# A change to a kernel

A Trainium2 kernel in raw Bass. Each change is traced through the code before it is run; then its result is given, and at the end why.

## The inputs

The reference program's inputs, by name, type and shape:

~~~text
x: float32 [3125, 128]
src: int32 [100000]
dst: int32 [100000]
edge_attr_32: float32 [100000, 32]
edge_type_8: int32 [100000]
edge_weight: float32 [100000]
L0_gnn_weight: float32 [128, 128]
L0_gnn_bias: float32 [128]
L0_gnn_bn_gamma: float32 [128]
L0_gnn_bn_beta: float32 [128]
L1_gnn_weight: float32 [8, 128, 128]
L2_gnn_att: float32 [8, 32]
L3_gnn_Wq: float32 [128, 128]
L3_gnn_bq: float32 [128]
L3_gnn_Wk: float32 [128, 128]
L3_gnn_bk: float32 [128]
L3_gnn_Wv: float32 [128, 128]
L3_gnn_bv: float32 [128]
L3_gnn_We: float32 [32, 8]
L3_gnn_be: float32 [8]
L3_gnn_Wo: float32 [128, 128]
L3_gnn_bo: float32 [128]
~~~

## The kernel

This version passes the check below. Parts that the changes do not touch are left out, as marked.

~~~python
import concourse.bass as bass
from concourse import mybir
from contextlib import ExitStack
F32 = mybir.dt.float32
BF16 = mybir.dt.bfloat16
I32 = mybir.dt.int32
ALU = mybir.AluOpType
ACT = mybir.ActivationFunctionType
AXX = mybir.AxisListType.X
ENG = mybir.EngineType
P = 128
N = 3125
F = 128
E = 100000
EF = 32
NREL = 8
HEADS = 8
HD = F // HEADS
NB = -(-N // P)
NBX = NB + 1
# ... lines 21 to 24 left out
EC = E // EP
REC = 16
D_, S_, T_, W_, POS_, EE_ = 0, 1, 2, 3, 4, 8
# ... lines 28 to 31 left out
HALF = 8
# ... lines 33 to 46 left out
MSG = F + 1
# ... lines 48 to 61 left out
AHEAD = 3
# ... lines 63 to 74 left out
P_CUT = 100
HALVES_A = -(-(P_CUT * EC // P + NB - 1) // HALF)
HALVES_B = -(-((E - P_CUT * EC) // P + NB) // HALF)
TM_A, TM_B = HALVES_A * HALF, HALVES_B * HALF
TM = TM_A + TM_B
NQ_A = -(-(P_CUT * EC // P + NB) // QUAD)
# ... lines 81 to 100 left out
SIDE = tuple(t - (QUAD if t // QUAD in DENSE else 0) for t in range(32, T_REAL - 24, 56))
DENSE_TILES = tuple(QUAD * q + j for q in DENSE for j in range(QUAD))
DENSE_HOTS, WORK_MASKS = 6, 2
# ... lines 104 to 109 stand in the diff
assert P_CUT * EC % P == 0 and HALVES_A % 2 == 0 and sorted(ORDER) == list(range(NQ_FULL)) and B_COL >= BODIES * 5
assert EP * EC == E and EC % (2 * ATT * ATT_BUFS) == 0 and NB % 2 == 1 and T * REC * 4 <= 56 * 1024
assert SPAN * 2 * F + QUAD * F + 2 * QUAD * HEADS <= T * REC and SPAN * (F + 1) + AHEAD * HALF + (TURNED + HOTS) * QUAD * F + STAGES * QUAD * (F + 1) <= T * REC and ROUNDS * SPAN == T and RING % 2 == RING % AHEAD == 0
assert BODY * HEADS == P and CHUNKS == 3
assert not set(SIDE) & set(DENSE_TILES) and DENSE_STEP > max(DENSE_REL)
assert SPAN * F + NB * F + (DENSE_HOTS // 2 + WORK_MASKS) * QUAD * P <= T * REC and NB * F // 2 <= NBX * (F + HEADS) - 2 * T
def gnn(nc, a, out):
    ctx = ExitStack()
    with ctx:
        def sb(name, shape, dt=F32):
            return ctx.enter_context(nc.sbuf_tensor(name, shape, dt))
        def sem(name):
            return ctx.enter_context(nc.semaphore(name))
        def dram(name, shape, dt=F32):
            return nc.dram_tensor(name, shape, dt, kind="Internal").ap()
        rec = dram("rec", [P * EC, REC])
        rec2 = dram("rec2", [P * EC, REC])
        msgs_all = dram("msgs", [2 * PLACES, MSG])
        msgs = msgs_all[0:PLACES, :]
        turned_all = dram("turned_all", [NQ_FULL, P, QUAD * P])
        late_msgs = dram("late_msgs", [NQ_B, P, QUAD * MSG])
# ... lines 131 to 135 left out
        work = sb("work", [P, T * REC])
        scores = sb("scores", [P, T * HEADS])
        flags = sb("flags", [P, CE + 1], BF16)
        X = sb("X", [P, NB, F])
        nodes = sb("nodes", [P, NBX, F])
        acc = sb("acc", [P, NBX, F + HEADS])
        arena = sb("arena", [P, AHEAD * HALF * P + 5 * T])
# ... lines 143 to 151 left out
        node_no = sb("node_no", [P, 1])
        ones = sb("ones", [P, P])
        lower = sb("lower", [P, P])
# ... lines 155 to 160 stand in the diff
        s_dst = sb("s_dst", [P, NBX, HEADS])
        we_blk = sb("we_blk", [P, QUAD * HEADS])
        be = sb("be", [P, HEADS])
# ... lines 164 to 170 left out
        col = sb("col", [P, 8, NB])
        stats = sb("stats", [P, NB, 6])
        cum = sb("cum", [P, 2, 28])
# ... lines 174 to 203 left out
        N_OH = AHEAD * HALF * P
        onehot = arena[:, 0:N_OH].rearrange("p (a b c) -> p a b c", a=AHEAD, c=P)
        fields = arena[:, N_OH:N_OH + 5 * T].rearrange("p (a t) -> p a t", a=5)
        onehot_t = onehot[:, 2, :, :].rearrange("p (a b) c -> p a b c", b=QUAD)
        flat_acc_0 = acc[:, :, :].rearrange("p b f -> p (b f)")
# ... lines 209 to 215 stand in the diff
        msg_seq = work[:, seq0:seq0 + SPAN * MSG].rearrange("p (i s f) -> p i s f", i=RING, f=MSG)
        group_rows = [work[:, c * P * REC:(c + 1) * P * REC] for c in range(TC - 1)] + [
            attr[:, :, :, :].rearrange("p a b c -> p (a b c)")[:, 0:P * REC]]
        src_lo = flags[:, 0:2 * T].bitcast(F32)
        src_lo_b = flags[:, 2 * T:2 * T + 2 * TM_B].bitcast(F32)
        src_f = fields[:, 1, :]
        weight = fields[:, 3, :]
        src_local = work[:, SPAN * MSG:SPAN * MSG + AHEAD * HALF]
        oht0 = SPAN * MSG + AHEAD * HALF
        onehot_tq = work[:, oht0:oht0 + TURNED * QUAD * P].rearrange("p (r q c) -> p r q c", q=QUAD, c=P)
        ohq0 = oht0 + TURNED * QUAD * P
        onehot_q = work[:, ohq0:ohq0 + HOTS * QUAD * P].rearrange("p (r q c) -> p r q c", q=QUAD, c=P)
        stage0 = ohq0 + HOTS * QUAD * P
        stage = work[:, stage0:stage0 + STAGES * QUAD * MSG].rearrange("p (r s w) -> p r s w", r=STAGES, w=MSG)
# ... lines 230 to 232 left out
        row_ring = work[:, 0:SPAN * F].rearrange("p (s w) -> p s w", w=F)
        dense0 = SPAN * F
        half = NB * F // 2
        node_parts = [part.bitcast(BF16).rearrange("p (b f) -> p b f", f=F) for part in (
            work[:, dense0:dense0 + half], work[:, dense0 + half:dense0 + 2 * half],
            acc[:, :, :].rearrange("p b f -> p (b f)")[:, 2 * T:2 * T + half])]
        dense0 += 2 * half
        dense_hot = work[:, dense0:dense0 + DENSE_HOTS * QUAD * P // 2].bitcast(BF16)\
            .rearrange("p (r e) -> p r e", e=QUAD * P)
        dense0 += DENSE_HOTS * QUAD * P // 2
        dense_mask = [work[:, dense0 + r * QUAD * P:dense0 + (r + 1) * QUAD * P] for r in range(WORK_MASKS)] + [
            arena[:, r * QUAD * P:(r + 1) * QUAD * P] for r in range(NREL - WORK_MASKS)]
        flat_nodes = nodes[:, :, :].rearrange("p b f -> p (b f)")
        dense_key = flat_nodes[:, 0:2 * QUAD * P].rearrange("p (r e) -> p r e", e=QUAD * P).bitcast(I32)
        dense_src, dense_rel = (flat_nodes[:, i * QUAD * P:(i + 1) * QUAD * P] for i in (2, 3))
        gat_ring = work[:, 0:SPAN * (F + HEADS)].rearrange("p (s w) -> p s w", w=F + HEADS)
        kv_ring = work[:, 0:SPAN * 2 * F].rearrange("p (s w) -> p s w", w=2 * F)
        prod = work[:, SPAN * 2 * F:SPAN * 2 * F + QUAD * F]
        raw0 = SPAN * 2 * F + QUAD * F
        raws = work[:, raw0:raw0 + 2 * QUAD * HEADS].rearrange("p (a w) -> p a w", a=2)
        span_oh = arena[:, 0:SPAN * P].rearrange("p (q j c) -> p q j c", j=QUAD, c=P)
        spare = SPAN * P
        seg_a = arena[:, spare:spare + P]
        seg_b = arena[:, spare + P:spare + 2 * P]
        turned = arena[0:HEADS, spare + 2 * P:spare + 3 * P]
        sc_ring = arena[:, spare + 3 * P:spare + 6 * P].rearrange("p (c w) -> p c w", c=CHUNKS)
        spare += 6 * P
        ends_sel = arena[:, spare:spare + 2 * BODY].rearrange("p (a t) -> p a t", a=2)
        ends_in = arena[0:HEADS, spare + 2 * BODY:spare + 4 * BODY].rearrange("p (a t) -> p a t", a=2)
        carry = arena[0:HEADS, spare + 4 * BODY:spare + 6 * BODY + 1]
        carry_col = arena[:, spare + 6 * BODY + 2:spare + 6 * BODY + 4]
        rescale = arena[0:HEADS, spare + 6 * BODY + 4:spare + 6 * BODY + 7]
# ... lines 265 to 276 left out
        scan_in = [onehot[:, 0, 4 * i:4 * i + 4, :] for i in range(2)]
        scan_id = [onehot[:, 1, 4 * i:4 * i + 4, :] for i in range(2)]
        ids_row = [onehot[0:HEADS, 2, :, :].rearrange("p a b -> p (a b)")[:, 0:T],
                   onehot[0:HEADS, 0, :, :].rearrange("p a b -> p (a b)")[:, 0:T]]
        same_row = [onehot[0:HEADS, 1, :, :].rearrange("p a b -> p (a b)")[:, 0:T],
                    flat_acc_0[0:HEADS, T:2 * T]]
        rel_oh = arena[:, N_OH:N_OH + REL_BUFS * QUAD * P].rearrange("p (q j c) -> p q j c", j=QUAD, c=P)
        spare_bank = banks[:, 7, :]
        beside = bn[:, :, :].rearrange("p (s a) f -> p s (a f)", s=2)
        rel_stage = work[:, NB * F:NB * F + TABS * NREL * F].rearrange("p (r w) -> p r w", r=TABS)
        rows_t = arena[:, 0:NB * F].rearrange("p (b f) -> p b f", f=F)
        scan_den = work[:, 4 * NB * F:4 * NB * F + NB * HEADS].rearrange("p (b h) -> p b h", h=HEADS)
        kv_stage = work[:, 2 * NB * F:4 * NB * F].rearrange("p (b w) -> p b w", w=2 * F)
        h4T = work[:, 2 * NB * F:2 * NB * F + 2 * QUAD * P].rearrange("p (r q c) -> p r q c", r=2, c=P)
        dst_i = scores[:, 0:EC].bitcast(I32)
# ... lines 292 to 294 left out
        key = scores[:, 4 * EC:5 * EC]
        hit = scores[:, 5 * EC:6 * EC]
        cnt = scores[:, 6 * EC:7 * EC]
        key_i = scores[:, 7 * EC:8 * EC].bitcast(I32)
        zeros = onehot[:, :, :, :].rearrange("p a b c -> p (a b c)")[:, 0:EC]
        place = onehot[:, :, :, :].rearrange("p a b c -> p (a b c)")[:, EC:2 * EC]
        flat_acc = acc[:, :, :].rearrange("p b f -> p (b f)")
# ... lines 302 to 307 stand in the diff
        sort_rec = acc[:, :, :].rearrange("p b f -> p (b f)")[:, EC:EC + HALF * REC].rearrange(
            "p (c w) -> p c w", w=REC)
        dst_id = acc[:, :, :].rearrange("p b f -> p (b f)")[:, 0:T]
        map_tmp = onehot[:, :, :, :].rearrange("p a b c -> p (a b c)")[:, 0:T]
        map_tmp2 = onehot[:, :, :, :].rearrange("p a b c -> p (a b c)")[:, T:2 * T]
# ... lines 313 to 317 left out
        def bc(ap, n):
            return ap.rearrange("p (k o) -> p k o", o=1).to_broadcast([ap.shape[0], ap.shape[1], n])
# ... lines 320 to 327 left out
        edges_in = sem("edges_in")
        first_in = sem("first_in")
        consts_in = sem("consts_in")
        x_in = sem("x_in")
        nxt_in = sem("nxt_in")
# ... lines 333 to 339 stand in the diff
        attr_t = sem("attr_t")
        attr_t_sb = sem("attr_t_sb")
        attr_mm = sem("attr_mm")
# ... lines 343 to 411 left out
        h_t = sem("h_t")
# ... lines 413 to 481 left out
        early, late = range(NB // 2), slice(NB // 2, NB)
# ... lines 483 to 528 left out
        def _(sp):
# ... lines 530 to 551 left out
            sp.dma_start(rec.rearrange("(p c) w -> p (c w)", c=EC), work[:, 0:EC * REC]).then_inc(rec_out, 16)
# ... lines 553 to 555 left out
            with sp.If(unsorted):
                sp.wait_ge(so_pass, 1)
                sp.dma_start(work[:, 0:EC * REC], rec2.rearrange("(p c) w -> p (c w)", c=EC)).then_inc(so_in, 16)
# ... lines 559 to 608 left out
            def load_half(first, h):
                sp.dma_start(msg_seq[:, h, :, :].rearrange("p s w -> p (s w)"),
                             msgs_p[:, bass.ds(first * MSG, HALF * MSG)]).then_inc(msg_in[h], 16)
# ... lines 612 to 618 left out
            def scatter_beside(a):
                i, k = divmod(a - SIDE_L0_FROM, SIDE_STEPS)
                if k == 0 and 0 <= i < len(SIDE_L0):
# ... lines 622 to 625 left out
                    sp.dma_start(beside[:, i % 2, 0:MSG], msg_ring[:, SIDE_L0[i] % SPAN, :]).then_inc(apart_in[i % 2], 16)
                i, k = divmod(a - SIDE_L0_FROM - 1, SIDE_STEPS)
                if 0 <= i < len(SIDE_L0):
# ... lines 629 to 635 left out
                    for j in range(SIDE_ROWS):
                        row = SIDE_ROWS * k + j
                        sp.dma_start(msgs_all[bass.ds(side_regs["rows"][SIDE_ROWS * (k % 2) + j], 1), :],
                                     beside[row:row + 1, i % 2, 0:MSG]).then_inc(apart_out[i % 2], 16)
# ... lines 640 to 724 left out
            sp.dma_start(out[0:half * P, :].rearrange("(b p) f -> p b f", p=P), X[:, 0:half, :])\
                .then_inc(out_done, 16)
            sp.wait_ge(h_out, 5 * NB)
            sp.dma_start(out[half * P:(NB - 1) * P, :].rearrange("(b p) f -> p b f", p=P), X[:, half:NB - 1, :])\
                .then_inc(out_done, 16)
            sp.dma_start(out[(NB - 1) * P:N, :], X[0:NLAST, NB - 1, :]).then_inc(out_done, 16)
            sp.wait_ge(out_done, 48)
        @block.gpsimd
        def _(pool):
            nc.gpsimd.memset(ident_w[:], 0.0).then_inc(iota_set, 1)
            nc.gpsimd.memset(lower[:], 1.0).then_inc(iota_set, 1)
            nc.gpsimd.memset(head_mask[:], 1.0).then_inc(iota_set, 1)
            nc.gpsimd.iota(iota_i[:], pattern=[[1, P]], base=0, channel_multiplier=0).then_inc(iota_set, 1)
            nc.gpsimd.iota(node_no_i[:], pattern=[[1, 1]], base=0, channel_multiplier=1).then_inc(iota_set, 1)
            nc.gpsimd.iota(tile_no_i, pattern=[[1, T]], base=0, channel_multiplier=0).then_inc(iota_set, 1)
# ... lines 740 to 745 left out
            nc.gpsimd.affine_select(out=head_mask[:], in_=head_mask[:], compare_op=ALU.is_ge, fill=0.0, base=0,
                                    pattern=[[-HD, HEADS]], channel_multiplier=1).then_inc(iota_set, 1)
            pool.wait_ge(iota_set, 9)
            nc.gpsimd.affine_select(out=head_mask[:], in_=head_mask[:], compare_op=ALU.is_ge, fill=0.0,
                                    base=HD - 1, pattern=[[HD, HEADS]], channel_multiplier=-1)\
# ... lines 751 to 760 stand in the diff
                nc.gpsimd.indirect_dma_start(
                    msgs, bass.IndirectOffsetOnAxis(ap=gap_i[:, 0, b:b + 1], axis=0),
                    bn[:, :, :].rearrange("p a f -> p (a f)")[:, 0:MSG], None,
# ... lines 764 to 766 left out
            with pool.If(unsorted):
                pool.wait_ge(rec_out, 16)
                for n, target in enumerate((rec2, rec)):
                    pool.wait_ge(so_place, n + 1)
                    c0, s0 = n * 2 * (EC // HALF), n * 16 * HALF * (EC // HALF)
                    with pool.Fori(0, EC // HALF) as g:
                        nc.gpsimd.tensor_copy(sort_rec, recs[:, bass.ds(g * HALF, HALF), :]).then_inc(so_copy, 1)
# ... lines 774 to 838 left out
        def _(act):
            act.dma_start(X[:, 0:NB - 1, :], a["x"][0:(NB - 1) * P, :].rearrange("(b p) f -> p b f", p=P))\
                .then_inc(x_in, 16)
            act.wait_ge(pads_set, 2)
            for rows in (slice(0, NLAST16), slice(NLAST16, NLAST)):
                act.dma_start(X[rows, NB - 1, :], a["x"][(NB - 1) * P:N, :][rows, :]).then_inc(x_in, 16)
# ... lines 845 to 848 left out
            def load(dst, src):
                act.dma_start(dst, src).then_inc(consts_in, 16)
            def load_consts():
                load(w_rel[:], a["L1_gnn_weight"].rearrange("r i o -> i r o"))
                for i, n in enumerate(("Wq", "Wk", "Wv")):
                    load(wqkv[:, i, :], a["L3_gnn_" + n])
                load(wo[:], a["L3_gnn_Wo"])
                for i, n in enumerate(("L0_gnn_bias", "L0_gnn_bn_gamma", "L0_gnn_bn_beta",
                                       "L3_gnn_bq", "L3_gnn_bk", "L3_gnn_bv", "L3_gnn_bo")):
                    load(vecs[:, i, :], a[n].rearrange("(o n) -> o n", o=1).to_broadcast([P, F]))
                load(be[:], a["L3_gnn_be"].rearrange("(o n) -> o n", o=1).to_broadcast([P, HEADS]))
                for h in range(HEADS):
                    for i in range(2):
                        load(att_col[HD * h:HD * (h + 1), i:i + 1],
                             a["L2_gnn_att"][h, HD * i:HD * (i + 1)].rearrange("(n o) -> n o", o=1))
            def squares(at):
                for i in range(2):
                    act.wait_ge(centred, at + i + 1)
                    nc.scalar.activation(H2[:, nodes_part(i), :], H[:, nodes_part(i), :], ACT.Square)\
                        .then_inc(squared, 1)
            def std(n):
                act.wait_ge(ln_var, at_ln[n - 1] + 1)
                nc.scalar.activation(col[:, 4, :], col[:, 3, :], ACT.Sqrt).then_inc(ln_sd, 1)
            def part_rows(n, i, bs, to):
                act.wait_ge(ln_var, at_ln[n] + i + 1)
                nc.scalar.activation(col[:, 4, bs], col[:, 3, bs], ACT.Sqrt).then_inc(ln_sd, 1)
                act.wait_ge(ln_rs, at_ln[n] + i + 1)
                return [lambda b=b: nc.scalar.activation(to(b), X[:, b, :], ACT.Relu, bias=col[:, 6, b:b + 1],
                                                         scale=col[:, 5, b:b + 1]).then_inc(h_blk, 1)
                        for b in range(bs.start, bs.stop)]
            def norm(n, b):
# ... lines 880 to 886 stand in the diff
                nc.scalar.activation(hT[:, b % 2, :], psT[:, b % 2, 0, :], ACT.Copy).then_inc(h_t_sb, 1)
            def soft_out(n, ex):
                ph = f"{n}"
                def apart(q):
                    if q >= QUADS:
                        act.wait_ge(agg, at_agg[ph] + QUAD * (q + 1 - QUADS))
                    for t in range(QUAD * q, QUAD * q + QUAD):
                        ins = nc.scalar.activation(span_oh[:, q % QUADS, t % QUAD, :], iota[:, :], ACT.Abs,
                                                   bias=dst_local[:, t:t + 1], scale=-1.0)
                    ins.then_inc(apart_rdy, 1)
                def together(q):
                    act.wait_ge(apart_rdy, (n - 1) * NQ_FULL + q + 1)
                    nc.scalar.activation(span_oh[:, q % QUADS, :, :], span_oh[:, q % QUADS, :, :], ACT.Relu,
                                         bias=ones[:, 0:1], scale=-1.0).then_inc(oh_rdy, 1)
                def body(i, k, q, linking):
                    done = at_chunk[ph] + i
                    if linking and k == 3:
                        act.wait_ge(diff_turned, done)
                        nc.scalar.activation(ex((i - 1) % CHUNKS),
                                             link_bank[:, 64:64 + P].rearrange("p (t h) -> p t h", h=HEADS),
                                             ACT.Exp, scale=-1.0).then_inc(ex_rdy, 1)
# ... lines 908 to 919 left out
                    if linking and k == 2:
                        act.wait_ge(diff_rdy, done)
                        nc.scalar.activation(rescale[:, 1:2], rescale[:, 0:1], ACT.Exp, scale=-1.0)\
                            .then_inc(rescale_exp, 1)
                for q in range(3):
                    apart(q)
                    together(q)
                steps(body)
# ... lines 928 to 934 stand in the diff
                              zero_rows[:, 0:(top - first) * MSG]).then_inc(tail_out, 16)
            transpose_out(0, 0)
            for b in range(NB):
# ... lines 938 to 944 stand in the diff
                if not isinstance(g, int) or i >= 2:
                    act.wait_ge(attr_mm, g * ATT_STEPS + (i - 1))
                nc.scalar.activation(onehot_t[:, i % 2, :, 0:EP], psT[:, i % 2, :, 0:EP], ACT.Copy)\
                    .then_inc(attr_t_sb, 1)
            def biases_out(g, i):
                act.wait_ge(attr_mm, g * ATT_STEPS + (i + 1))
                nc.scalar.activation(recs[0:EP, bass.ds(g * (ATT_STEPS * ATT) + i * ATT, ATT), EE_:EE_ + HEADS],
                                     psG[0:EP, i % 2, 0, :].rearrange("p (c h) -> p c h", h=HEADS), ACT.Copy)\
                    .then_inc(bias_put, 1)
# ... lines 954 to 959 stand in the diff
                field_out(nc.scalar.copy, act, s)
            for q in range(NQ_FULL):
                act.wait_ge(tr_done, q + 1)
# ... lines 963 to 979 left out
            def norm_next():
                if not held["rows"] and part_starts:
                    i = len(REL_PARTS) - len(part_starts)
                    part_starts.pop(0)
                    held["rows"] = part_rows(1, i, REL_PARTS[i], lambda b: nodes[:, b, :])
# ... lines 985 to 1004 left out
            def apart(q):
                if q >= REL_BUFS:
                    act.wait_ge(agg, at_agg["1"] + QUAD * (q - REL_BUFS + 1))
                for t in range(QUAD * q, QUAD * q + QUAD):
                    ins = nc.scalar.activation(rel_oh[:, q % REL_BUFS, t % QUAD, :], iota[:, :], ACT.Abs,
                                               bias=dst_local[:, t:t + 1], scale=-1.0)
                ins.then_inc(apart_rdy, 1)
            def together(q):
                act.wait_ge(apart_rdy, q + 1)
                nc.scalar.activation(rel_oh[:, q % REL_BUFS, :, :], rel_oh[:, q % REL_BUFS, :, :], ACT.Relu,
                                     bias=ones[:, 0:1], scale=-1.0).then_inc(oh_rdy, 1)
# ... lines 1016 to 1025 left out
            def four_out(i):
                b, k = QUAD * i, min(QUAD, NB - QUAD * i)
                act.wait_ge(h_t, 2 * NB + b + k)
# ... lines 1029 to 1042 left out
            rows = part_rows(3, 0, NORM_PARTS[0], lambda b: H[:, b, :])
            starts = [p.start for p in NORM_PARTS]
            for b in range(NB):
# ... lines 1046 to 1049 left out
                if b + 1 in starts:
                    i = starts.index(b + 1)
                    rows = part_rows(3, i, NORM_PARTS[i], lambda b: H[:, b, :])
                    rows.pop(0)()
                act.wait_ge(h_t, 3 * NB + b + 1)
# ... lines 1055 to 1060 left out
        def _(pe):
            def node_products(n, weights):
                def wait_block(b):
                    if n < 4:
# ... lines 1065 to 1071 stand in the diff
                def turn_next(b):
                    wait_block(b + 1)
                    nc.tensor.transpose(psT[:, (b + 1) % 2, 0, :], rows[:, b + 1, :], ident).then_inc(h_t, 1)
# ... lines 1075 to 1092 left out
            def turn_four(i):
# ... lines 1094 to 1097 left out
                ins.then_inc(h_t, k)
            def head_products(i):
                b, k = QUAD * i, min(QUAD, NB - QUAD * i)
                pe.wait_ge(h_t_sb, 2 * NB + b + k)
                for j in range(k):
                    ins = nc.tensor.matmul(banks[:, i, 16 * j:16 * (j + 1)], h4T[:, i % 2, j, :],
                                           att_blk[:], start=True, stop=True)
# ... lines 1105 to 1304 left out
            pe.wait_ge(consts_in, 16 * N_CONSTS)
# ... lines 1306 to 1384 left out
            nc.tensor.transpose(psT[:, 0, 0, :], H[:, 0, :], ident).then_inc(h_t, 1)
            for b in range(NB):
                if b + 1 < NB:
                    wait_rows(pe, 3, b + 1)
                    nc.tensor.transpose(psT[:, (b + 1) % 2, 0, :], H[:, b + 1, :], ident).then_inc(h_t, 1)
# ... lines 1390 to 1403 left out
            soft_pass(3, lambda r: nodes[:, bass.ds(r, 1), :], F, lambda s: kv_ring[:, s, F - HEADS:2 * F])
            node_products(4, [wo[:]])
        @block.vector
        def _(dve):
# ... lines 1408 to 1410 left out
            def row_stats(b0, b1):
                for b in range(b0, b1):
                    V.bn_stats(stats[:, b, :], X[:, b, :])
            def row_vars(bs):
                drain()
                V.tensor_tensor(col[:, 0, bs], stats[:, bs, 1], stats[:, bs, 4], ALU.add)
                V.tensor_tensor(col[:, 1, bs], stats[:, bs, 1], stats[:, bs, 4], ALU.subtract)
                V.tensor_tensor(col[:, 2, bs], stats[:, bs, 2], stats[:, bs, 5], ALU.add)
                drain()
                V.tensor_tensor(col[:, 3, bs], col[:, 1, bs], col[:, 1, bs], ALU.mult)
                V.tensor_scalar(col[:, 7, bs], col[:, 0, bs], 0.5, None, ALU.mult)
                drain()
                V.scalar_tensor_tensor(col[:, 2, bs], col[:, 3, bs], F / 4.0, col[:, 2, bs], ALU.mult, ALU.add)
                drain()
                V.tensor_scalar(col[:, 3, bs], col[:, 2, bs], 1.0 / F, LN_EPS, ALU.mult, ALU.add).then_inc(ln_var, 1)
            def row_scales(count, bs):
                dve.wait_ge(ln_sd, count)
                V.reciprocal(col[:, 5, bs], col[:, 4, bs])
                drain()
                V.scalar_tensor_tensor(col[:, 6, bs], col[:, 7, bs], -1.0, col[:, 5, bs], ALU.mult, ALU.mult)\
                    .then_inc(ln_rs, 1)
# ... lines 1432 to 1440 stand in the diff
                put(b, pout(b)).then_inc(h_out, 1)
            def soft_pass(n, f0, weights, score):
                ph, d0 = f"{n}", (F if f0 == 0 else 0)
                def segments(ch):
# ... lines 1445 to 1450 left out
                    V.tensor_tensor(ends_sel, rep(tile_sel[:], 2), bc(seg_b[:, ::P - 1], BODY), ALU.mult)\
                        .then_inc(ends_rdy, 1)
                def carries(ch):
# ... lines 1454 to 1463 left out
                    for d in range(2):
                        ins = V.tensor_tensor(carry_exp[:, d, :].rearrange("p (t h) -> p t h", h=HEADS),
                                              rep(ident[0:HEADS, 0:HEADS], BODY),
                                              bc(carry[:, d * (BODY + 1):d * (BODY + 1) + BODY], HEADS), ALU.mult)
                    ins.then_inc(carry_rdy, 1)
                def shifts(ch):
# ... lines 1470 to 1479 left out
                    if n == 2:
                        V.scalar_tensor_tensor(seg_a, seg_b, 0.0, turn_bank[:, 0:P], ALU.max, ALU.subtract)
                        V.scalar_tensor_tensor(rescale[:, 0:1], seg_b[0:HEADS, 0:1], 0.0, rescale[:, 2:3],
                                               ALU.max, ALU.subtract).then_inc(diff_rdy, 1)
                    else:
                        V.tensor_tensor(seg_a, seg_b, turn_bank[:, 0:P], ALU.subtract)
                        V.tensor_tensor(rescale[:, 0:1], seg_b[0:HEADS, 0:1], carry[:, 0:1], ALU.subtract)\
# ... lines 1487 to 1495 left out
                def scale_first(ch, block):
# ... lines 1497 to 1500 left out
                    V.tensor_tensor(rows, rows, bc(by, HD), ALU.mult).then_inc(scaled, 1)
# ... lines 1502 to 1546 left out
            def shares(eps_op, f0):
# ... lines 1548 to 1552 left out
                for i in range(2):
                    bs = nodes_part(i)
                    k = bs.stop - bs.start
                    ins = V.tensor_tensor(H[:, bs, :].rearrange("p b (h d) -> p b h d", d=HD),
# ... lines 1557 to 1563 left out
            V.memset(dst_i, PADKEY)
            V.memset(src_i, PADKEY).then_inc(pads_set, 1)
            V.memset(X[:, NB - 1, :], 0.0)
# ... lines 1567 to 1572 left out
            V.memset(nodes[:, NB, :], 0.0)
# ... lines 1574 to 1580 left out
            dve.wait_ge(iota_set, 10)
            V.tensor_copy(iota[:], iota_i[:])
            V.tensor_copy(map_rhs, tile_no_i)
# ... lines 1584 to 1589 stand in the diff
            dve.wait_ge(x_in, 48)
# ... lines 1591 to 1597 stand in the diff
            V.tensor_tensor(vio[:, 1:2], dst_i[:, EC - 1:EC], nxt[:, 0:1], ALU.is_gt)
            drain()
            V.tensor_reduce(vio[:, 0:1], hit[:, 0:EC - 1], AXX, ALU.add)
            V.tensor_copy(key, dst_i)
            V.tensor_copy(cnt, src_i)
# ... lines 1603 to 1614 stand in the diff
            for i in range(2):
                V.tensor_scalar(tot[:, i * NB:(i + 1) * NB], totc[:, 0:NB], phase[:, i:i + 1], None, ALU.mult)
            V.tensor_scalar(key_i, src_i, 7, None, ALU.arith_shift_right)
            drain()
            V.tensor_copy(key, key_i).then_inc(counts_set, 1)
            dve.wait_ge(work_zero, 1)
            V.tensor_copy(recs[:, :, D_], dst_i)
            V.tensor_copy(recs[:, :, S_], src_i)
            dve.wait_ge(rest_in, 4 * 16)
            V.tensor_copy(recs[:, :, T_], typ_i)
            V.tensor_copy(recs[:, :, W_], w_in)
# ... lines 1626 to 1629 left out
            V.tensor_scalar(rounded[:, 0:1], below[:, 1:2], float(P - 1), None, ALU.add)
            V.tensor_copy(rounded[:, 1:2], below[:, 0:1])
            V.tensor_tensor(bounds[:, 2:4], below[:, 4:6], below[:, 2:4], ALU.subtract)
            V.tensor_tensor(some[:], below[:, 1:2], below[:, 0:1], ALU.is_gt)
            drain()
            V.tensor_scalar(rounded[:, 2:4], bounds[:, 2:4], float(P - 1), None, ALU.add)
# ... lines 1636 to 1640 left out
            V.tensor_tensor(n_tiles[:, 0:1], rounded_f[:, 0:1], rounded_f[:, 1:2], ALU.subtract)
# ... lines 1642 to 1648 left out
            V.tensor_tensor(shift[:], rounded_f[:, 1:2], first_tile[:, 0:1], ALU.subtract)
            for i, top in enumerate((0, TM_A)):
                V.tensor_scalar(bounds[:, i:i + 1], first_tile[:, 1 + i:2 + i], float(top), float(P), ALU.add, ALU.mult)
            drain()
            V.tensor_tensor(bounds[:, 2:4], bounds[:, 2:4], bounds[:, 0:2], ALU.add)
            for i, top in enumerate((0, TM_A)):
                V.tensor_scalar(bounds[:, 4 + i:5 + i], end_tile[:, 1 + i:2 + i], float(top), float(P), ALU.add, ALU.mult)
# ... lines 1656 to 1680 left out
            V.tensor_scalar(gap_i[:, 0, :], gap[:, 0, :], float(PLACES), None, ALU.add).then_inc(gap_set, 1)
            def places(n):
                with dve.Fori(0, n) as b:
                    V.tensor_scalar(hit, key, iota[:, bass.ds(b, 1)], None, ALU.is_equal)
                    drain()
                    V.tensor_tensor_scan(cnt, hit, zeros, base[:, bass.ds(b, 1)], ALU.add, ALU.add)
                    drain()
                    V.tensor_tensor(cnt, cnt, hit, ALU.mult)
# ... lines 1689 to 1691 left out
            V.tensor_scalar(hits[0], key, iota[:, 0:1], None, ALU.is_equal)
            drain()
            for b in range(NB):
                V.tensor_tensor_scan(ranks[b % 2], hits[b % 3], zeros, base[:, b:b + 1], ALU.add, ALU.add)
                if b + 1 < NB:
                    V.tensor_scalar(hits[(b + 1) % 3], key, iota[:, b + 1:b + 2], None, ALU.is_equal)
# ... lines 1698 to 1701 left out
            V.tensor_copy(recs[:, :, POS_], place).then_inc(recs_set, 1)
            V.tensor_copy(vio[:, 0:1], zeros[:, 0:1]).then_inc(flag_set, 1)
            unsorted = dve.value_load(flag[0:1, 0:1], min_val=0, max_val=1)
            with dve.If(unsorted):
                dve.wait_ge(rec_out, 16)
                for n in range(2):
                    if n:
                        dve.wait_ge(so_in, 16)
                    V.tensor_copy(dst_i, recs[:, :, D_])
                    V.memset(place, 0.0)
                    drain()
                    if n:
                        V.tensor_scalar(key_i, dst_i, 6, None, ALU.arith_shift_right)
                    else:
                        V.tensor_scalar(key_i, dst_i, NKEY - 1, None, ALU.bitwise_and)
                    drain()
                    V.tensor_copy(key, key_i)
                    drain()
                    with dve.Fori(0, NKEY) as b:
                        V.tensor_scalar(hit, key, iota[:, bass.ds(b, 1)], 0.0, ALU.is_equal, ALU.add,
                                        accum_out=tot[:, bass.ds(b, 1)])
# ... lines 1723 to 1725 left out
                    V.tensor_tensor(totc[:], totc[:], tot[:], ALU.subtract).then_inc(so_tot, 1)
                    dve.wait_ge(so_base, n + 1)
                    V.tensor_scalar(base[:], psG[:, 1, 0, 0:NKEY], -1.0, None, ALU.add)
                    drain()
                    places(NKEY)
                    V.tensor_copy(place_i, place).then_inc(so_place, 1)
# ... lines 1732 to 1740 stand in the diff
                V.tensor_scalar(map_tmp2[0:NBX, :], tile_no[0:NBX, :], end_tile[:, m:m + 1], None, ALU.is_lt)
                drain()
                V.tensor_tensor(map_tmp[0:NBX, :], map_tmp[0:NBX, :], map_tmp2[0:NBX, :], ALU.mult)
# ... lines 1744 to 1747 left out
                if m == 0:
                    for c in range(TC):
                        k = min(P, T - c * P)
                        V.scalar_tensor_tensor(group_f[0:k, c:c + 1], node_no[0:k, :], float(c * P),
                                               psG[0:k, 1, 3, c:c + 1], ALU.add, ALU.add)
                    drain()
                    for c in range(TC):
                        k = min(P, T - c * P)
                        V.tensor_scalar(group_i[0:k, c:c + 1], group_f[0:k, c:c + 1], float(GROUPS - 1), None, ALU.min)
                    V.tensor_copy(vio[:, 1:2], zeros[:, 0:1]).then_inc(map_set, 1)
                if m == 2:
                    ps = psA[:, 0:2, :].rearrange("p a b -> p (a b)")
                    V.tensor_copy(maps[96:P, B_COL:B_COL + TM_B + HALF], ps[96:P, 0:TM_B + HALF])
                    V.tensor_scalar(src_lo_b, ps[:, 0:TM_B], float(P), None, ALU.mult)
                    drain()
                    continue
                for c in range(2):
# ... lines 1765 to 1767 left out
                    V.tensor_scalar((src_lo if m else block_lo)[:, cs], ps, float(P), None, ALU.mult)
                    if m == 0:
                        V.tensor_scalar(map_tmp2[:, c * NH:(c + 1) * NH], ps[:, ::QUAD], float(NBX - QUAD), None, ALU.min)
# ... lines 1771 to 1773 left out
                for c in range(2):
                    ps = psA[64:96, 2 * c:2 * c + 2, :].rearrange("p a b -> p (a b)")[:, 0:T // 2]
                    V.tensor_tensor(maps[64:96, c * (T // 2):(c + 1) * (T // 2)].rearrange("p (q j) -> p q j", j=QUAD),
                                    ps.rearrange("p (q j) -> p q j", j=QUAD),
                                    bc(map_tmp2[64:96, c * NH:(c + 1) * NH], QUAD), ALU.subtract)
# ... lines 1779 to 1783 left out
            V.tensor_scalar(vio[:, 1:2], node_no[:], float(T), float(PLACES), ALU.mult, ALU.add)
# ... lines 1785 to 1792 left out
            V.tensor_scalar(map_rhs, src_f, float(NB * P - 1), None, ALU.min)
# ... lines 1794 to 1796 left out
            V.tensor_scalar(map_tmp, dst_local[:, 0:T], float(P), None, ALU.is_lt)
            V.tensor_scalar(map_tmp2, dst_local[:, 0:T], 0.0, None, ALU.is_ge)
            V.scalar_tensor_tensor(idx_b[:, 0:T], map_rhs, float(NREL), fields[:, 2, :], ALU.mult, ALU.add)
# ... lines 1800 to 1807 left out
            V.scalar_tensor_tensor(fields[:, 0, :], fields[:, 0, :], float(TM), fields[:, 4, :], ALU.mult, ALU.add)
            V.tensor_scalar(dst_id, dst_id, -1.0, None, ALU.add)
            drain()
            V.tensor_tensor(fields[:, 0, :], fields[:, 0, :], tile_no, ALU.subtract)
# ... lines 1812 to 1815 left out
            def hot_deep(i):
# ... lines 1817 to 1819 left out
                for j in range(QUAD):
                    ins = V.tensor_scalar(onehot_q[:, i % HOTS, j, :], iota[:, :],
# ... lines 1822 to 1826 left out
            for i, q in enumerate(ORDER):
# ... lines 1828 to 1838 left out
                    j = q - NQ_A
                    to, made = stage[:, j % STAGES, :, :], stage_rdy
                    if j >= STAGES:
                        dve.wait_ge(stage_out[j % STAGES], 16 * (j // STAGES))
# ... lines 1843 to 1848 stand in the diff
            V.tensor_copy(iota_ps, iota[:, :])
            drain()
            def prepare(h):
# ... lines 1852 to 1856 left out
                V.tensor_tensor(local, msg_seq[:, h % RING, :, F], low, ALU.subtract)\
                    .then_inc(src_sub, 1)
                dve.wait_ge(src_sub, h + 1)
                V.tensor_tensor(onehot[:, b, :, :], rep(iota_ps, HALF), bc(local, P), ALU.is_equal).then_inc(oh_rdy, 1)
# ... lines 1861 to 1868 left out
            V.tensor_scalar(idx_a[:, 0:T], src_f, float(NB * P - 1), None, ALU.min)
            for i in range(2):
                bs = nodes_part(i)
                dve.wait_ge(sums_done, i + 1)
                V.tensor_tensor(H[:, bs, :], block_sums[:, bs, :], rep(vecs[:, 0, :], bs.stop - bs.start), ALU.add)\
                    .then_inc(bn_in, 1)
            def fold(src, to):
                V.tensor_reduce(to, src[:, late.start:NB - 1, :].rearrange("p b f -> p f b"), AXX, ALU.add)\
                    .then_inc(bn_in, 1)
            drain()
            fold(H, bn[:, 1, :])
# ... lines 1880 to 1882 left out
            for i in range(2):
                bs = nodes_part(i)
                V.tensor_tensor(H[:, bs, :], H[:, bs, :], rep(bn[:, 0, :], bs.stop - bs.start), ALU.subtract)\
# ... lines 1886 to 1937 left out
            def widen(m):
                k = min(QUAD, BODIES - QUAD * m)
                V.tensor_copy(scan_in[m % 2][:, 0:k, :].rearrange("p a (t h) -> p (a t) h", h=HEADS),
                              bc(dst_id[:, QUAD * BODY * m:BODY * (QUAD * m + k)], HEADS)).then_inc(ids_wide, 1)
# ... lines 1942 to 1980 left out
            def dense_quad(k):
# ... lines 1982 to 1990 left out
                for b in range(NB):
# ... lines 1992 to 1994 left out
                    V.tensor_scalar(dense_hot[:, n % DENSE_HOTS, :], dense_src, thr[:, b:b + 1], node_no[:, 0:1],
                                    ALU.subtract, ALU.is_equal).then_inc(hot_rdy, 1)
# ... lines 1997 to 2013 left out
            V.memset(nodes[:, 0, 0:1], 0.0).then_inc(parts_set, 1)
# ... lines 2015 to 2122 left out
~~~

## The check

Each version is built for the chip and then run in the instruction-level simulator with its race detector on. The run must end, and the outputs must be finite and agree with the reference within bounds. A version can fail by a data race, a semaphore race, a deadlock, NaN or inf, wrong values, a read of memory that it has not written, or a refusal by the build. The simulator fills memory that was never written with NaN and refuses most reads of bytes that still belong to an earlier tile.

## Change 1, to the kernel above

~~~diff
--- before.py
+++ after.py
@@ -104,6 +104,7 @@
 DENSE_PARTS = tuple(range(-(-NB * i // 5), -(-NB * (i + 1) // 5)) for i in range(5))
 DENSE_REL = {6: range(0, NREL // 2), 7: range(NREL // 2, NREL)}
 N_FIRST = 1 + QUAD
+ACT_COUNTS = 14
 N_CONSTS = 5 + 7 + 1 + 2 * HEADS
 PLACES = P * TM
 assert LAST_Q * QUAD + QUAD - 1 >= E // P + QUAD - 1
@@ -155,6 +156,8 @@
         iota = sb("iota", [P, P])
         iota_i = sb("iota_i", [P, P], I32)
         thr = sb("thr", [P, NKEY])
+        thr_half = sb("thr_half", [P, ACT_COUNTS])
+        signs = sb("signs", [P, ACT_COUNTS])
         head_mask = sb("head_mask", [P, HEADS])
         att_col = sb("att_col", [P, 2])
         att_blk = sb("att_blk", [P, 2 * HEADS])
@@ -209,7 +212,7 @@
         recs = work[:, 0:EC * REC].rearrange("p (c w) -> p c w", w=REC)
         H = work[:, 0:NB * F].rearrange("p (b f) -> p b f", f=F)
         H2 = work[:, NB * F:2 * NB * F].rearrange("p (b f) -> p b f", f=F)
-        zero_rows = work[:, 2 * NB * F:2 * NB * F + max(TM_A - P_CUT * EC // P, TM_B - (E - P_CUT * EC) // P) * MSG]
+        zero_rows = arena[:, N_OH:N_OH + max(TM_A - P_CUT * EC // P, TM_B - (E - P_CUT * EC) // P) * MSG]
         sc_t = scores[:, :].rearrange("p (t h) -> p t h", h=HEADS)
         msg_ring = work[:, 0:SPAN * MSG].rearrange("p (s w) -> p s w", w=MSG)
         seq0 = SPAN * MSG + AHEAD * HALF
@@ -302,6 +305,7 @@
         hits = hit, key_i.bitcast(F32), flat_acc[:, 0:EC]
         ranks = [psA[:, 4 * i:4 * i + 4, :].rearrange("p a b -> p (a b)")[:, 0:EC] for i in range(2)]
         unused = [hits[0], hits[1], flat_acc[:, 0:EC], flat_acc[:, 3 * T:3 * T + EC]]
+        unused_act = onehot[:, 2, :, :].rearrange("p a b -> p (a b)").bitcast(BF16)
         base_ps = psA[:, 2:4, :].rearrange("p a (b c) -> p (a b) c", c=P)
         ident = ident_w[:, HEADS:HEADS + P]
         place_i = acc[:, :, :].rearrange("p b f -> p (b f)")[:, 0:EC].bitcast(I32)
@@ -333,7 +337,8 @@
         rest_in = sem("rest_in")
         row_zero = sem("row_zero")
         work_zero = sem("work_zero")
-        work_free = sem("work_free")
+        rows_added = sem("rows_added")
+        some_counted = sem("some_counted")
         iota_set = sem("iota_set")
         dve_consts = sem("dve_consts")
         attr_in = [sem(f"attr_in{i}") for i in range(ATT_BUFS)]
@@ -751,10 +756,8 @@
                 .then_inc(iota_set, 1)
             nc.gpsimd.memset(bn[:, :, :], 0.0).then_inc(row_zero, 1)
             nc.gpsimd.memset(zero_rows, 0.0).then_inc(row_zero, 1)
-            pool.wait_ge(work_free, 1)
-            pool.wait_ge(h_t, NB)
+            nc.gpsimd.memset(recs[:, :, POS_ + 1:REC], 0.0).then_inc(work_zero, 1)
             pool.wait_ge(tail_out, 32)
-            nc.gpsimd.memset(recs[:, :, POS_ + 1:REC], 0.0).then_inc(work_zero, 1)
             pool.wait_ge(row_zero, 2)
             pool.wait_ge(gap_set, 1)
             for b in range(2 * NB):
@@ -880,7 +883,7 @@
                 if b in early:
                     if b == 0:
                         act.wait_ge(ln_rs, at_ln[n] + 1)
-                    nc.scalar.activation(H[:, b, :], X[:, b, :], ACT.Relu, bias=col[:, 6, b:b + 1],
+                    nc.scalar.activation(nodes[:, b, :], X[:, b, :], ACT.Relu, bias=col[:, 6, b:b + 1],
                                          scale=col[:, 5, b:b + 1]).then_inc(h_blk, 1)
             def transpose_out(n, b):
                 act.wait_ge(h_t, n * NB + b + 1)
@@ -928,7 +931,6 @@
             std(1)
             for b in early:
                 norm(0, b)
-            load_consts()
             act.wait_ge(row_zero, 2)
             for first, top in ((P_CUT * EC // P, TM_A), (TM_A + (E - P_CUT * EC) // P, TM)):
                 act.dma_start(msgs.rearrange("(p t) w -> p (t w)", t=TM)[:, first * MSG:top * MSG],
@@ -938,7 +940,15 @@
                 if b + 1 < NB:
                     transpose_out(0, b + 1)
                 act.wait_ge(h_mm, b + 1)
+                if b == 0:
+                    act.wait_ge(rows_added, 1)
                 nc.scalar.activation(nodes[:, b, :], pout(b)[:, 0:F], ACT.Copy).then_inc(h_out, 1)
+                if b == 0:
+                    act.wait_ge(edges_in, 4 * 16)
+                if b < ACT_COUNTS:
+                    nc.scalar.activation(unused_act[:, b % 2 * EC:(b % 2 + 1) * EC], dst_i, ACT.Sign,
+                                         bias=thr_half[:, b:b + 1], scale=-1.0, accum_out=signs[:, b:b + 1])\
+                        .then_inc(some_counted, 1)
             act.wait_ge(work_zero, 1)
             def attr_out(g, i):
                 act.wait_ge(attr_t, g * ATT_STEPS + (i + 1))
@@ -954,6 +964,7 @@
             attr_rounds(act, 0, 1, attr_out, biases_out)
             attr_rounds(act, 1, ATT_ROUNDS, attr_out, biases_out)
             biases_out(ATT_ROUNDS - 1, ATT_STEPS - 1)
+            load_consts()
             for s in range(1, 2 * TC, 2):
                 field_out(nc.scalar.copy, act, s)
             for s in range(2 * TC, 4 * TC):
@@ -1065,7 +1076,7 @@
                         wait_rows(pe, n, b)
                     elif b == 0:
                         pe.wait_ge(h_rdy, at_rdy[n] + 1)
-                rows = nodes if n == 1 else H
+                rows = H if n == 4 else nodes
                 wait_block(0)
                 nc.tensor.transpose(psT[:, 0, 0, :], rows[:, 0, :], ident).then_inc(h_t, 1)
                 part_starts = [p.start for p in REL_PARTS] if n == 1 else []
@@ -1432,9 +1443,9 @@
             def layernorm(n):
                 row_stats(0, NB)
                 row_vars(slice(0, NB))
-                V.tensor_tensor(H[:, late, :], X[:, late, :], bc(col[:, 7, late], F), ALU.subtract)
+                V.tensor_tensor(nodes[:, late, :], X[:, late, :], bc(col[:, 7, late], F), ALU.subtract)
                 row_scales(at_ln[n - 1] + 1, slice(0, NB))
-                V.scalar_tensor_tensor(H[:, late, :], H[:, late, :], 0.0, bc(col[:, 5, late], F), ALU.max, ALU.mult)\
+                V.scalar_tensor_tensor(nodes[:, late, :], nodes[:, late, :], 0.0, bc(col[:, 5, late], F), ALU.max, ALU.mult)\
                     .then_inc(h_rdy, 1)
             def block_out(n, b, put):
                 dve.wait_ge(h_mm, n * NB + b + 1)
@@ -1584,6 +1595,7 @@
             drain()
             V.tensor_copy(tile_no, map_rhs)
             V.tensor_scalar(thr[:], iota[:, 0:NKEY], float(P), None, ALU.mult)
+            V.tensor_scalar(thr_half[:], iota[:, 0:ACT_COUNTS], float(P), -0.5, ALU.mult, ALU.add)
             V.tensor_copy(node_no[:], node_no_i[:]).then_inc(dve_consts, 1)
             V.tensor_scalar(phase[:, 0:1], node_no_i[:], P_CUT, None, ALU.is_lt)
             V.tensor_scalar(phase[:, 1:2], node_no_i[:], P_CUT, None, ALU.is_ge)
@@ -1591,7 +1603,7 @@
             layernorm(1)
             drain()
             wait_rows(dve, 0, early[-1])
-            V.tensor_tensor(X[:, :, :], X[:, :, :], H, ALU.add).then_inc(work_free, 1)
+            V.tensor_tensor(X[:, :, :], X[:, :, :], nodes[:, 0:NB, :], ALU.add).then_inc(rows_added, 1)
             dve.wait_ge(edges_in, 4 * 16)
             dve.wait_ge(nxt_in, 16)
             V.tensor_tensor(hit[:, 0:EC - 1], dst_i[:, 0:EC - 1], dst_i[:, 1:EC], ALU.is_gt)
@@ -1603,12 +1615,15 @@
             drain()
             V.tensor_tensor(vio[:, 2:3], vio[:, 0:1], vio[:, 1:2], ALU.add)
             for b in range(NBX + 1):
-                V.tensor_scalar(unused[b % 2], key, thr[:, b:b + 1], 0.0, ALU.is_lt, ALU.add,
-                                accum_out=cum[:, 0, b:b + 1])
+                if b >= ACT_COUNTS:
+                    V.tensor_scalar(unused[1], key, thr[:, b:b + 1], 0.0, ALU.is_lt, ALU.add,
+                                    accum_out=cum[:, 0, b:b + 1])
                 V.tensor_scalar(unused[2 + b % 2], cnt, thr[:, b:b + 1], 0.0, ALU.is_lt, ALU.add,
                                 accum_out=cum[:, 1, b:b + 1])
-                if b % 2 == 1:
+                if b % 2 == 1 or b >= ACT_COUNTS:
                     drain()
+            dve.wait_ge(some_counted, ACT_COUNTS)
+            V.tensor_scalar(cum[:, 0, 0:ACT_COUNTS], signs[:], 0.5, EC / 2.0, ALU.mult, ALU.add)
             drain()
             V.tensor_tensor(totc[:, 0:NB], cum[:, 1, 1:NB + 1], cum[:, 1, 0:NB], ALU.subtract)
             drain()
@@ -1732,9 +1747,6 @@
                 dve.wait_ge(so_pass, 2)
             with dve.Else():
                 dve.nop()
-            dve.wait_ge(consts_in, 16 * N_CONSTS)
-            V.tensor_scalar(att_blk[:, 0:HEADS], head_mask[:], att_col[:, 0:1], None, ALU.mult)
-            V.tensor_scalar(att_blk[:, HEADS:2 * HEADS], head_mask[:], att_col[:, 1:2], None, ALU.mult)
             drain()
             for m in range(3):
                 V.tensor_scalar(map_tmp[0:NBX, :], tile_no[0:NBX, :], first_tile[:, m:m + 1], None, ALU.is_ge)
@@ -1843,6 +1855,9 @@
                 V.tensor_tensor(to[:, :, 0:F], ps_got[i % DEEP],
                                 bc(weight[:, QUAD * q:QUAD * q + QUAD], F), ALU.mult)
                 V.tensor_copy(to[:, :, F], src_f[:, QUAD * q:QUAD * q + QUAD]).then_inc(made, 1)
+            dve.wait_ge(consts_in, 16 * N_CONSTS)
+            V.tensor_scalar(att_blk[:, 0:HEADS], head_mask[:], att_col[:, 0:1], None, ALU.mult)
+            V.tensor_scalar(att_blk[:, HEADS:2 * HEADS], head_mask[:], att_col[:, 1:2], None, ALU.mult)
             dve.wait_ge(tr_done, NQ_FULL)
             iota_ps = spare_bank[:, 0:P]
             drain()
~~~

### Trace

1. The hunks, in the diff's order.
 - `ACT_COUNTS = 14` is added, with two SBUF tensors `thr_half` and `signs`, each [128, 14] fp32.
 - `zero_rows` moves from `work` to `arena[:, N_OH:...]`, over the bytes of `fields`.
 - `unused_act` is a BF16 view of `onehot[:, 2]`.
 - `work_free` goes; `rows_added` and `some_counted` arrive.
 - Pool clears `recs` columns 5 to 15 at once and loses the `work_free` and `h_t` waits.
 - The layer 0 normalised rows go to `nodes` instead of `H` (ScalarE, VectorE, and `rows` on TensorE).
 - `load_consts()` moves behind the attribute rounds.
 - ScalarE takes 14 of the `dst` counts.
 - VectorE adds `thr_half`, changes its counting loop, and moves the `consts_in` wait and `att_blk` later.

2. Sizes. `EP * EC == E`, `P_CUT * EC % P == 0` and the `scores` views agree with EC = 800 and EP = 125. NB = 25.
 - `HALVES_A` = ceil((625+24)/8) = 82, so TM_A = 656 and its tail is 31.
 - `HALVES_B` = ceil((156+25)/8) = 23, so TM_B = 184 and its tail is 28.
 - `zero_rows` is 31 × 129 = 3999 columns. `arena` holds 5·T behind N_OH. T must hold at least 781 + 25 = 806 tiles, so 5·T ≥ 4030 and the view fits.
 - `unused_act` holds 1024 × 2 = 2048 BF16; 2 × 800 = 1600 fit.
 - The two new tensors add 112 bytes per partition, which is small.

3. Are the ScalarE counts the same numbers? Bias is `P*b - 0.5` and scale is -1, so Sign sees 128b - 0.5 - dst. It is +1 for dst < 128b, -1 otherwise, and never 0. The sum is 2c - 800, and `0.5 * sum + EC / 2.0` gives c. At b = 0 the argument is negative, the sum -800 and c = 0. At b = 13 the threshold is 1663.5. Pad partitions hold `PADKEY`, which is meant to exceed every threshold. ±1 is exact in BF16, and the Trainium skill's activation-table page says the accumulator adds fp32 results. The values match.

4. Who writes the count's inputs first? `thr_half` is written after the drain behind `V.tensor_copy(iota[:], iota_i[:])`. ScalarE waits for `rows_added` at b = 0, and VectorE increments that far later, behind drains. `dst_i` is covered by `act.wait_ge(edges_in, 4 * 16)`, the same value VectorE uses, and the pad memset by `act.wait_ge(pads_set, 2)`. `signs` is read after `dve.wait_ge(some_counted, ACT_COUNTS)`; 14 increments come from b = 0..13. A rewrite of `dst_i` in the sort branch follows that wait.

5. Does `unused_act` collide? Its bytes start at arena column 2048. `zeros` and `place` end at 1600, and `map_tmp2` ends at 2T ≤ 1792 (T·16·4 ≤ 56 KiB). Counts b and b+2 write the same half. Between them, count b+2 comes after the `h_mm` wait for b+3. That needs the `h_t_sb` of `transpose_out(0, b + 2)`, which ScalarE issued after count b. The Trainium skill calls the ScalarE queue strict FIFO, so the earlier write is finished. `onehot_t` is written by the same engine, eleven blocks and their `h_mm` waits after count 13. Closed.

6. Does `nodes` carry both row sets safely? ScalarE writes blocks 0..11 and VectorE writes 12..24; these are disjoint. `X += nodes[:, 0:NB, :]` comes after `wait_rows(dve, 0, early[-1])` and a drain. The product copy into `nodes[:, 0, :]` waits for `rows_added`, so the residual has read every block. TensorE's transpose of block b precedes `h_mm` b+1, on which the copy waits. At b = 11 the copy touches block 11 while TensorE may read block 13; at b = 24 nothing is left to read. In `node_products`, n = 1 already read `nodes` and n = 4 still reads `H`. Layer 3 uses its own printed transposes of `H`; layer 2 uses `turn_four`.

7. Is the early clear of `recs` safe without the dropped waits? They protected the layer 0 rows in `H`, a view of `work`; the `tail_out` wait, now behind the clear, protected `zero_rows`, formerly in `work`. The layer 0 normalised rows no longer go to `H` and `zero_rows` is in `arena`, so no printed early access reaches `work` beforehand. VectorE's and ScalarE's writes still wait for `work_zero`.

8. Can `fields` be written while the tail DMAs still read `zero_rows`? `work_zero` no longer implies `tail_out`, so the question is real. Pool waits `tail_out` 32 before the gap scatters, and everything later on Pool follows in its program. The field transposes take their rows from a gather indexed by `group_i`, and the skill makes indirect DMA a GPSIMD job. `field_out` needs those rows, so it lies behind Pool's wait. The gather's own lines are left out. `tile_no_i` is a view placed on a left-out line; nothing printed puts it in `fields`.

9. Is there a cycle through `rows_added` or `some_counted`? `rows_added` needs `h_blk` from ScalarE's early blocks, `ln_sd` and `x_in`, all issued ahead of ScalarE's loop. `some_counted` needs `h_mm` up to 14, which comes from transposes of rows already normalised. At b = 0 ScalarE waits for `edges_in`, filled by DMA after `pads_set`. The tail DMAs are issued before the loop, so Pool's wait is met.

10. Can the moved constants deadlock or arrive late? `load_consts()` follows `biases_out(ATT_ROUNDS - 1, ATT_STEPS - 1)`. It therefore needs TensorE to finish the attribute rounds without `consts_in`. TensorE's wait is printed, but its surroundings are left out. `N_FIRST = 1 + QUAD` points to a separate early load for layer 0 and the edge weights. VectorE's wait sits behind the `ORDER` loop, and ScalarE issues the loads before `field_out`, so VectorE's progress does not gate them. The printed use `vecs[:, 0, :]` comes after the new wait, and `att_blk` is written well before `head_products`.

11. Do the drains in the counting loop suffice? For b < 14 only `unused[2 + b % 2]` is written, drained after each pair. From b = 14 every trip drains, so the single `unused[1]` is not rewritten undrained. `cum[:, 0, 0:14]` is written before the drain that precedes `totc`. `key_i` shares bytes with `unused[1]` and is rewritten after drains.

12. Weighing: no fault follows from the printed lines. The riskiest new access is the product copy into `nodes[:, 0, :]`, closed by `act.wait_ge(rows_added, 1)`. Next is the reuse of `fields` behind `pool.wait_ge(tail_out, 32)`. The remaining doubt is the unprinted place of TensorE's `consts_in` wait. The forecast is that the version passes.

Verdict before the run: it passes the check (chance of passing: 80 in 100).

### Result

The version passed the check. It also gave the right result on a Trainium2 chip.

## Why change 1 passed

A near version failed with a data race:

~~~text
RaceCondition: Single-core race (core 0)
WRITE(scores) without proper synchronization with prior op WRITE(scores) which is DVE instruction #63, but this WRITE is only synchronized with DVE instructions through #62.
Prior Instruction I-129724 : DVE TensorTensor wait:S[nxt_in]>=16 out=[dt.float32@scores_set+4000:[[6528, 128], [1, 799]]] in=[dt.int32@scores_set:[[6528, 128], [1, 799]], dt.int32@scores_set+1:[[6528, 128], [1, 799]]] op=AluOpType.is_gt 
[cut]
~~~

From that version to this one:

~~~diff
--- before.py
+++ after.py
@@ -306,4 +306,5 @@
         ranks = [psA[:, 4 * i:4 * i + 4, :].rearrange("p a b -> p (a b)")[:, 0:EC] for i in range(2)]
         unused = [hits[0], hits[1], flat_acc[:, 0:EC], flat_acc[:, 3 * T:3 * T + EC]]
+        unused_act = onehot[:, 2, :, :].rearrange("p a b -> p (a b)").bitcast(BF16)
         base_ps = psA[:, 2:4, :].rearrange("p a (b c) -> p (a b) c", c=P)
         ident = ident_w[:, HEADS:HEADS + P]
@@ -946,5 +947,5 @@
                     act.wait_ge(edges_in, 4 * 16)
                 if b < ACT_COUNTS:
-                    nc.scalar.activation(hit.bitcast(BF16)[:, b % 2 * EC:(b % 2 + 1) * EC], dst_i, ACT.Sign,
+                    nc.scalar.activation(unused_act[:, b % 2 * EC:(b % 2 + 1) * EC], dst_i, ACT.Sign,
                                          bias=thr_half[:, b:b + 1], scale=-1.0, accum_out=signs[:, b:b + 1])\
                         .then_inc(some_counted, 1)
~~~

The easiest place to break is the discarded output of the new ScalarE counts. ScalarE starts them after `act.wait_ge(rows_added, 1)` and `act.wait_ge(edges_in, 4 * 16)`. The increment of `rows_added` sits on the `X` addition, and VectorE's next compute instruction, behind two waits, writes `hit` with `ALU.is_gt`. So the counts are ordered after the addition but not after that write.

The near version put the Sign results in `hit.bitcast(BF16)`. The message names the prior write as I-129724, an `is_gt` on DVE at `scores_set+4000`. `hit` starts at 5·EC = 5·800 = 4000, so it is that buffer. The later write is ordered only through DVE #62, likely the addition, while the `is_gt` is #63. The second party is cut off in the message, but the diff gives it: the Sign activation's output is the only access that differs, and with it moved the check passes. `V.tensor_reduce(vio[:, 0:1], hit[:, 0:EC - 1], AXX, ALU.add)` then reads `hit`, so a stray write could corrupt the sortedness test (not run).

`unused_act = onehot[:, 2, :, :]...` keeps it right. The counts write arena columns 2048 to 2847 through it. `zeros` and `place` end at 1600 and `map_tmp2` at 2T = 1632, with T = 6528/8 = 816. The deciding rule, two writes that no semaphore orders, comes from the message.

The trace in hindsight. Step 5 decided it: it placed the Sign output at column 2048, clear of `zeros`, `place` and `map_tmp2`. It did not compare this with `hit`, and step 12 ranked the copy into `nodes` as riskier; the near run shows that the output's destination had already failed once. One clause of step 10 is too wide: VectorE's progress does gate the constant loads, since ScalarE waits for `rows_added` in its loop before `load_consts()`. That increment stands ahead of VectorE's own `consts_in` wait, so no cycle follows. Step 5 takes completion of an earlier ScalarE write from strict FIFO, which is an inference about order. Steps 2, 3, 6, 8 and 10 rest partly on left-out lines: EP, `PADKEY`, `turn_four`, the gather and TensorE's surroundings of `consts_in`. The message's 799 columns and offset of 4000 agree with EC = 800. The simulator pass leaves no doubt in step 10 about a deadlock in the simulated run; the correct chip result was reported separately.

To carry over. When work moves to a second engine, check its discarded full-width output as a write too: find the first engine's next write to those bytes after the semaphore increment that the moved work waits for.
